# A change to a kernel

A Trainium2 kernel in raw Bass. Each change is traced through the code before it is run; then its result is given, and at the end why.

## The inputs

From the reference program:

~~~python
kernel_name = 'mk_conv_seq_d4_conv_nhwc768_r2_ee526c'
~~~

The reference program's inputs, by name, type and shape:

~~~text
x: float32 [2, 64, 64, 384]
L0_conv_w1: float32 [2, 8, 48, 48]
L0_conv_b1: float32 [2, 8, 48]
L0_conv_w2: float32 [2, 8, 48, 48]
L0_conv_b2: float32 [2, 8, 48]
L1_conv_ln1_g: float32 [384]
L1_conv_ln1_b: float32 [384]
L1_conv_ln2_g: float32 [384]
L1_conv_ln2_b: float32 [384]
L1_conv_w1: float32 [2, 8, 48, 48]
L1_conv_b1: float32 [2, 8, 48]
L1_conv_w2: float32 [2, 8, 48, 48]
L1_conv_b2: float32 [2, 8, 48]
L1_conv_mlp_w1: float32 [384, 1536]
L1_conv_mlp_b1: float32 [1536]
L1_conv_mlp_w2: float32 [1536, 384]
L1_conv_mlp_b2: float32 [384]
L2_conv_w1r: float32 [48, 48]
L2_conv_w1i: float32 [48, 48]
L2_conv_b1: float32 [48, 2]
L2_conv_w2r: float32 [48, 48]
L2_conv_w2i: float32 [48, 48]
L2_conv_b2: float32 [48, 2]
L3_conv_w1: float32 [8, 48, 48, 2]
L3_conv_b1: float32 [8, 48, 2]
L3_conv_w2: float32 [8, 48, 48, 2]
L3_conv_b2: float32 [8, 48, 2]
~~~

## The kernel

This version passes the check below. Parts that the changes do not touch are left out, as marked.

~~~python
from contextlib import ExitStack
import concourse.bass as bass
from concourse import mybir
ALU = mybir.AluOpType
ACT = mybir.ActivationFunctionType
F32 = mybir.dt.float32
F32R = mybir.dt.float32r
P = 128
BATCH, SIDE, CHANNELS = 2, 64, 384
BLOCKS, BLOCK = 8, 48
PAIR = 2 * BLOCK
PAIRS = CHANNELS // PAIR
HALF = SIDE // 2
# ... lines 14 to 24 left out
LAYERS = 4
SPAN = BATCH * HALF
CHAN = 8
CHUNKS = BLOCK // CHAN
TWINS = CHUNKS // 2
PIECES = ((0, 0), (0, 1), (1, 1), (1, 0))
ROWCHUNK = 8
ROWCHUNKS = SIDE // ROWCHUNK
PARTS = 4
PART_ROWS = SIDE // PARTS
COLS = 8
RING = CHUNKS
AHEAD = 3
STATS = PAIRS + 1
# ... lines 39 to 45 stand in the diff
W_COLS = BIAS + 1
MINUS = ROWS
READY_SECOND = MINUS + BLOCK
READY_BIAS = READY_SECOND + PAIR
W_ALL = READY_BIAS + 1
W_STEPS = 6
class Layer:
    def __init__(self, index, kh, forward, inverse, act, shrink, norm):
# ... lines 54 to 61 stand in the diff
        self.n = len(sizes)
        self.f1_at = [0, 3, 6] if self.full else [0, 1, 2]
        self.centre_at = [0, 0, 1, 2, 2, 3]
        self.f5_at = [2, 3, 4, 5, 6, 7] if self.full else [1, 1, 2, 2, 3, 3]
    def column(self, slot):
        if slot >= SPAN:
            return slot - SPAN, C_D2B
        return slot, C_D2A if slot < BATCH else C_D2
LAYER = [Layer(0, SIDE, 1.0, 1.0 / SIDE, ACT.Relu, True, False),
         Layer(1, HALF, 1.0 / SIDE, 1.0, ACT.Gelu, False, True),
         Layer(2, SIDE, 1.0 / SIDE, 1.0, ACT.Relu, True, False),
         Layer(3, SIDE, 1.0 / SIDE, 1.0, ACT.Relu, True, False)]
SEGMENTS = [(0, BLOCKS), (BLOCKS, 2 * BLOCKS), (2 * BLOCKS, 4 * BLOCKS)]
UNITS = LAYERS * PAIRS
def layer_of(g):
    return LAYER[g // BLOCKS]
# ... lines 78 to 97 stand in the diff
    return unit % 3 if unit < 2 * PAIRS else (unit - 2 * PAIRS) % 3
def uses_before(unit):
# ... lines 100 to 109 stand in the diff
    return sum(TWINS * (2 if leads(n) else 4) for n in range(g)) + k * (2 if leads(g) else 4)
def z_shared_before(g, k=0):
    return sum(2 * TWINS for n in range(g) if leads(n)) + (2 * k if leads(g) else 0)
def at_slot(order, t):
    return [k for k, slot in enumerate(order) if slot == t]
def iterate(engine, count, body):
    body(0, False)
    with engine.Fori(1, count - 1) as i:
        body(i, False)
    body(count - 1, True)
# ... lines 120 to 124 left out
def build(nc, x, consts, spectral, lncols, ln1, cols, w1, w2, b2, out):
    with ExitStack() as ctx:
        def sb(name, shape):
            return ctx.enter_context(nc.sbuf_tensor(name, shape, F32))
        def sbr(name, shape):
            return ctx.enter_context(nc.sbuf_tensor(name, shape, F32R))
        def sem(name):
            return ctx.enter_context(nc.semaphore(name))
        after = [nc.dram_tensor(f"after_{n}", (BATCH, SIDE * SIDE, CHANNELS), F32).ap() for n in range(4)]
        layer_in = [x, after[0], after[2], after[3]]
        layer_out = [after[0], after[1], after[3], out]
        const = sb("const", [P, C_COLS])
        lnrow = sb("lnrow", [P, 2, CHANNELS])
# ... lines 138 to 150 left out
        with ExitStack() as scope:
            def sb(name, shape, dtype=F32):
                return scope.enter_context(nc.sbuf_tensor(name, shape, dtype))
            xs.extend([sb("xs1", [P, SIDE, PAIR]), sb("xs2", [P, SIDE, PAIR])])
            with nc.sbuf_tensor("wraw", [P, WPART], F32) as wraw:
                pass
# ... lines 157 to 163 stand in the diff
            v = sb("v", [P, 2, SIDE, BLOCK])
            wstage = sb("wstage", [P, 2, 2, W_COLS])
            w = [sb(f"w{n}", [P, 2, W_ALL]) for n in range(2)]
        with ExitStack() as scope:
            def sb(name, shape, dtype=F32):
                return scope.enter_context(nc.sbuf_tensor(name, shape, dtype))
# ... lines 170 to 180 left out
            sb("rest2", [P, SIDE * STATS * 6 + RING * CHAN * SIDE - 2 * 4 * CHANNELS - KC * TOKENS])
            with nc.sbuf_tensor("w2raw", [P, KC * HIDDEN], F32) as w2raw:
                pass
            w2l = sb("w2l", [P, KC * HIDDEN], F32R)
            w2h = sb("w2h", [P, KC * HIDDEN], F32R)
            gl = sb("gl", [P, 4, TOKENS], F32R)
            xh = sb("xh", [P, 2, 4, CHANNELS])
            mth[0] = sb("mth0", [P, KC, TOKENS], F32R)
# ... lines 189 to 196 stand in the diff
        s_first, s_second, s_const, s_wts = sem("s_first"), sem("s_second"), sem("s_const"), sem("s_wts")
        x_loaded = [sem(f"x_loaded{n}") for n in range(3)]
        stored = [sem(f"stored{n}") for n in range(3)]
        x_first = sem("x_first")
        w_loaded, w_ready = [sem("w_loaded0"), sem("w_loaded1")], sem("w_ready")
        f1_done, f2_done, m1_done, m2_done = sem("f1_done"), sem("f2_done"), sem("m1_done"), sem("m2_done")
        f5_done, f6_done = sem("f5_done"), sem("f6_done")
# ... lines 204 to 212 stand in the diff
        w1_loaded, w1_low = sem("w1_loaded"), sem("w1_low")
        w2_loaded, w2_high, w2_low = sem("w2_loaded"), sem("w2_high"), sem("w2_low")
        m_loaded = [sem("m_loaded0"), sem("m_loaded1")]
        m_stored = [sem("m_stored0"), sem("m_stored1")]
        st2_done, mv2_ready, rs2_step, rstd2_ready = sem("st2_done"), sem("mv2_ready"), sem("rs2_step"), sem("rstd2_ready")
        xh_ready, skip_ready = sem("xh_ready"), sem("skip_ready")
        head_copied, tail_copied = sem("head_copied"), sem("tail_copied")
        turned, mt_ready, mt_high, mt_low = sem("turned"), sem("mt_ready"), sem("mt_high"), sem("mt_low")
        mm1_done, g_ready, g_high, g_low = sem("mm1_done"), sem("g_ready"), sem("g_high"), sem("g_low")
        mm2_done, om_ready = sem("mm2_done"), sem("om_ready")
        def basis(col, width=P):
            return const[:, col:col + width]
        ident = basis(C_ID)
# ... lines 226 to 230 left out
        def residual(g, first, rows):
            n = g % 2
            return xs[buffer_of(g // 2)][:, first:first + rows, n * BLOCK:(n + 1) * BLOCK]
        def spectrum_piece(g, k, j, a, banks):
            first = 2 * k * CHAN + j
            to = z[a * SIDE:(a + 1) * SIDE, g % 2, :, first:first + 2 * CHAN - 1:2]
            data = ps[j * SIDE:(j + 1) * SIDE, banks[0]:banks[1] + 1, :]
# ... lines 238 to 244 left out
        block = ctx.enter_context(nc.Block())
        @block.sync
        def _(sp):
            def load_weights(unit):
                layer, i = unit // PAIRS, unit % PAIRS
                if unit >= 2:
                    sp.wait_ge(w_ready, W_STEPS * (unit - 1))
# ... lines 252 to 254 left out
            def load_rows(unit, b, part, rows=PART_ROWS):
                first = part * PART_ROWS
                sp.dma_start(xs[buffer_of(unit)][b * SIDE:(b + 1) * SIDE, first:first + rows, :],
                             image(layer_in[unit // PAIRS], b, first, rows, unit)
                             ).then_inc(x_loaded[buffer_of(unit)], 16)
            def load_tile(r, n):
                for b in range(BATCH):
                    sp.dma_start(xm[b * SIDE:(b + 1) * SIDE, r], tile_view(after[1], b, n)).then_inc(m_loaded[r], 16)
            def load_unit(unit):
                for part in range(PARTS):
                    for b in range(BATCH):
# ... lines 266 to 272 stand in the diff
                                                         part * PART_ROWS:(part + 1) * PART_ROWS, :]
                                     ).then_inc(stored[buffer_of(unit)], 16)
                    if unit == 2 * PAIRS - 1 and part == 1:
                        sp.wait_ge(stored[buffer_of(unit)], LOADS * uses_before(unit) + 2 * 16 * BATCH)
                        load_tile(1, 1)
            def wait_stored(unit):
                sp.wait_ge(stored[buffer_of(unit)], LOADS * (uses_before(unit) + 1))
            def split_loads():
                for m in range(WPARTS):
                    if m:
                        sp.wait_ge(wpart_high, m)
                    sp.dma_start(wraw[:, :], w1[m // 2 * P:(m // 2 + 1) * P, m % 2 * WPART:(m % 2 + 1) * WPART]
                                 ).then_inc(wpart_loaded, 16)
            def units(first, last):
                load_weights(first + 2)
                for unit in range(first, last):
                    if unit == 2 * PAIRS - 1:
# ... lines 290 to 294 left out
                        sp.wait_ge(f2_done, groups_before(2 * BLOCKS))
# ... lines 296 to 300 left out
                    if unit == 2 * PAIRS - 3:
# ... lines 302 to 304 left out
                        sp.dma_start(b2row[:, :], b2.partition_broadcast(P)).then_inc(s_wts, 16)
                    elif unit + 3 < last:
                        wait_stored(unit)
                        if unit < PAIRS:
                            sp.wait_ge(st_done, SIDE * (unit + 1 if unit < PAIRS - 1 else STATS))
                        load_unit(unit + 3)
            def token_mlp_moves():
                wait_stored(2 * PAIRS - 1)
                def body(i, last):
                    for r in range(2):
                        if last and r == 1:
                            sp.wait_ge(m_stored[0], 16 * BATCH * TILES // 2)
                            sp.wait_ge(m_stored[1], 16 * BATCH * (TILES // 2 - 1))
# ... lines 318 to 320 left out
                        sp.wait_ge(om_ready, 4 * (r + 1) + i * 8)
# ... lines 322 to 327 left out
                sp.wait_ge(m_stored[1], 16 * BATCH * TILES // 2)
                sp.wait_ge(tail_copied, 1)
            sp.dma_start(const[:, 0:C_D2], consts[:, 0:C_D2]).then_inc(s_first, 16)
# ... lines 331 to 333 left out
            sp.dma_start(const[:, C_D2:C_ID], consts[:, C_D2:C_ID]).then_inc(s_second, 16)
# ... lines 335 to 338 left out
            sp.dma_start(const[:, C_ID:], consts[:, C_ID:]).then_inc(s_const, 16)
# ... lines 340 to 344 left out
            sp.dma_start(lncol[:, :, :], lncols).then_inc(s_wts, 16)
            sp.dma_start(colp[:, :], cols).then_inc(s_wts, 16)
# ... lines 347 to 355 left out
        def _(pe):
            def f1(g, k):
                L = layer_of(g)
                chunk = CHUNKS * g + 2 * k + 1
                if L.norm and g == BLOCKS:
                    pe.wait_ge(rows_ready, SIDE)
                elif L.norm:
                    pe.wait_ge(xn_ready, chunk - CHUNKS * (BLOCKS + 1) + 1)
                else:
                    pe.wait_ge(xt_ready, chunk + 1 - (CHUNKS * BLOCKS if L.index > 1 else 0))
                free = z_before(g, k - 1 if leads(g) and k == TWINS - 1 else k)
                shared = z_shared_before(g, k - 1 if k == TWINS - 1 else 0)
                if free:
                    pe.wait_ge(z_ready, free)
                if shared:
# ... lines 371 to 377 stand in the diff
                        rows = slice(b * SIDE, (b + 1) * SIDE)
                        for j in range(2):
                            mm = pe.matmul(ps[j * SIDE:(j + 1) * SIDE, banks[b], c * SPAN:(c + 1) * SPAN],
                                           xn[rows, slot, first + j, :], const[rows, C_D1:C_D1 + SPAN],
                                           start=True, stop=True)
                mm.then_inc(f1_done, 1)
            def f2(g, t):
                L = layer_of(g)
                if t == 0:
                    pe.wait_ge(z_ready, z_before(g + 1))
                    if leads(g):
                        pe.wait_ge(z_shared, z_shared_before(g + 1))
# ... lines 390 to 392 left out
                start, size = L.groups[t]
                for n in range(size):
                    slot, col = L.column(start + n)
                    for a in range(2):
                        mm = pe.matmul(ps[a * SIDE:a * SIDE + BLOCK, F2_BANK, n * L.kh:(n + 1) * L.kh],
                                       z[:, g % 2, slot, :], basis(col + a * SIDE, L.kh), start=True, stop=True)
                mm.then_inc(f2_done, 1)
            def m1(g, t):
                L = layer_of(g)
# ... lines 402 to 404 left out
                n = groups_before(g) + t
                pe.wait_ge(zf_ready, n + 1)
                width = L.groups[t][1] * L.kh
                for rows in (slice(0, SIDE), slice(SIDE, ROWS)):
                    mm = pe.matmul(ps[rows, M1_BANK, 0:width], w[unit % 2][0:MIX, g % 2, rows],
                                   zf[0:MIX, n % 2, 0:width], start=True, stop=True)
                mm.then_inc(m1_done, 1)
            def m2(g, t):
# ... lines 413 to 421 stand in the diff
                    for c in range(size):
                        col = READY_SECOND if start + c < SPAN else MINUS
                        for a in range(2):
                            for k in (0, HALF):
                                mm = pe.matmul(ps[a * SIDE + k:a * SIDE + k + HALF, bank, c * BLOCK:(c + 1) * BLOCK],
                                               h[0:ROWS, n % 2, c * SIDE + k:c * SIDE + k + HALF],
                                               mix[0:ROWS, g % 2, col + a * BLOCK:col + (a + 1) * BLOCK],
# ... lines 429 to 442 stand in the diff
                n = CHUNKS * g + k
# ... lines 444 to 462 stand in the diff
                if k == 0:
# ... lines 464 to 476 stand in the diff
                for g in range(first, last):
                    L = layer_of(g)
                    for t in range(L.n):
                        if t:
                            m1(g, t - 1)
                        elif g > first:
                            m1(g - 1, layer_of(g - 1).n - 1)
# ... lines 484 to 500 stand in the diff
                            f5(g - 1, k)
                        if t:
                            m2(g, t - 1)
                        elif g > first:
                            m2(g - 1, layer_of(g - 1).n - 1)
                g = last - 1
                m1(g, layer_of(g).n - 1)
                for k in range(L.first_rows, 4):
                    f6(g - 1, k)
                m2(g, layer_of(g).n - 1)
                f6(g - 1, 4)
# ... lines 512 to 517 left out
            def turn(r, i, k):
# ... lines 519 to 522 left out
                for j in range(4):
                    mm = pe.transpose(ps[:, TURN_BANKS[k % 2], j * P:(j + 1) * P],
                                      xh[:, r, j, k * P:(k + 1) * P], ident)
                mm.then_inc(turned, 1)
            def token_mlp():
                def first(r, i, n):
# ... lines 529 to 534 left out
                    for k in range(KC):
                        at = slice(k * HIDDEN + n * P, k * HIDDEN + (n + 1) * P)
                        for m, (a, b) in enumerate([(w1h, mth), (w1h, mtl), (w1l, mth)]):
                            mm = pe.matmul(ps[:, MM1_BANKS[n % 2], :], a[:, at], b[r][:, k, :],
                                           start=k == 0 and m == 0, stop=k == KC - 1 and m == 2)
                    mm.then_inc(mm1_done, 1)
                def second(r, i, n):
# ... lines 542 to 547 left out
                    for j in range(4):
                        part = slice(j * P, (j + 1) * P)
                        for m, (a, b) in enumerate([(gh, w2h), (gh, w2l), (gl, w2h)]):
                            mm = pe.matmul(ps[:, MM2_BANKS[j], 0:CHANNELS], a[:, n % 4, part], b[:, at],
                                           start=n == 0 and m == 0, stop=n == HC - 1 and m == 2)
                        if n == HC - 1:
                            mm.then_inc(mm2_done, 1)
# ... lines 555 to 575 left out
        def _(act):
            def f1(g, k, pieces):
                act.wait_ge(f1_done, TWINS * g + k + 1)
                banks = LEAD_BANKS[k] if leads(g) else F1_BANKS
                for j, a in pieces:
                    to, data = spectrum_piece(g, k, j, a, banks)
                    act.activation(to, data, ACT.Copy, scale=layer_of(g).forward).then_inc(z_ready, 1)
            def normalise_row(r):
                if r == 0:
                    act.wait_ge(f1_done, TWINS * BLOCKS)
                    act.wait_ge(x_loaded[buffer_of(PAIRS)], LOADS * (uses_before(PAIRS) + 1))
                if r % ROWCHUNK == 0:
                    act.wait_ge(rstd_ready, r // ROWCHUNK + 1)
                act.activation(xn[:, :, :, r], xs[buffer_of(PAIRS)][:, r, 0:BLOCK].rearrange("p (k c) -> p k c", c=CHAN),
                               ACT.Identity, scale=rstd[:, r:r + 1], bias=shift[:, r:r + 1]).then_inc(rows_ready, 1)
            def f2(g, t):
                L = layer_of(g)
# ... lines 593 to 595 left out
                to, data = zf[0:MIX, n % 2, 0:width], ps[0:MIX, F2_BANK, 0:width]
                if not L.norm:
                    act.activation(to, data, ACT.Copy).then_inc(zf_ready, 1)
                    return
                block = g - BLOCKS
                if g == BLOCKS and t == 0:
                    act.wait_ge(s_wts, 48)
                    act.wait_ge(col_ready, 1)
# ... lines 604 to 606 left out
                else:
                    done.then_inc(zf_part, 1)
                    act.wait_ge(zf_part, block + 1)
                    step = slice(0, BATCH * L.kh, L.kh)
                    act.activation(zf[0:BLOCK, n % 2, step], ps[0:BLOCK, F2_BANK, step], ACT.Identity,
                                   scale=lncol[0:BLOCK, 0, block:block + 1],
                                   bias=lncol[0:BLOCK, 1, block:block + 1]).then_inc(zf_ready, 1)
            def m1(g, t):
                L = layer_of(g)
                n = groups_before(g) + t
                act.wait_ge(m1_done, n + 1)
                width = L.groups[t][1] * L.kh
                act.activation(h[0:ROWS, n % 2, 0:width], ps[0:ROWS, M1_BANK, 0:width],
                               L.act, bias=w[g // 2 % 2][0:ROWS, g % 2, READY_BIAS:W_ALL]).then_inc(h_ready, 1)
# ... lines 621 to 633 stand in the diff
                    act.wait_ge(f6_done, ROWCHUNKS * (g - 1))
                act.activation(v[:, g % 2, :, k * CHAN:(k + 1) * CHAN],
                               ps[:, bank, :].rearrange("p (c h) -> p h c", h=SIDE), ACT.Copy,
                               scale=layer_of(g).inverse).then_inc(v_ready, 1)
            def split(m):
                act.wait_ge(wpart_loaded, 16 * (m + 1))
                act.activation(w1h[:, m * WPART:(m + 1) * WPART], wraw[:, :], ACT.Copy).then_inc(wpart_high, 1)
            def spectral(first, last):
                if LAYER[first // BLOCKS].norm:
# ... lines 643 to 646 left out
                for g in range(first, last):
                    L = layer_of(g)
# ... lines 649 to 697 left out
            def token_mlp():
                def first(r, i, n):
                    act.wait_ge(mm1_done, HC * r + n + 1 + i * (2 * HC))
                    wait_past(act, g_low, HC * r + n - 1 + i * (2 * HC))
                    act.activation(g[:, n % 2, :], ps[:, MM1_BANKS[n % 2], :], ACT.Gelu,
                                   bias=colp[:, n:n + 1]).then_inc(g_ready, 1)
                    act.wait_ge(g_ready, HC * r + n + 1 + i * (2 * HC))
                    act.activation(gh[:, n % 4, :], g[:, n % 2, :], ACT.Copy).then_inc(g_high, 1)
# ... lines 706 to 708 left out
                        if 0 <= t - TURN_AT < KC and following:
                            turn(*following, t - TURN_AT)
                def body(i, last):
                    tile(0, i, (1, i))
                    tile(1, i, None if last else (0, i + 1))
# ... lines 714 to 720 stand in the diff
                for n in range(HC // 2):
                    split_second(n)
                for k in range(KC):
                    turn(0, 0, k)
                for n in range(HC // 2, HC):
# ... lines 726 to 728 left out
                act.activation(xs[buffer_of(2 * PAIRS)][:, SIDE - 4:, :], om[:, 1, :, 0:PAIR],
                               ACT.Copy).then_inc(tail_copied, 1)
# ... lines 731 to 734 left out
        @block.vector
        def _(dve):
            def f1(g, k):
                dve.wait_ge(f1_done, TWINS * g + k + 1)
                for j, a in PIECES[2:4]:
                    to, data = spectrum_piece(g, k, j, a, LEAD_BANKS[k])
# ... lines 741 to 783 stand in the diff
                        data = xs[buffer_of(g // 2)][:, r, :]
                        if last:
                            data = data[:, g % 2 * BLOCK:(g % 2 + 1) * BLOCK]
                        dve.bn_stats(st[:, r, g - PAIRS + 1 if last else g // 2, :], data).then_inc(st_done, 1)
                    if g == BLOCKS - 1:
                        dve.wait_ge(st_done, (STATS - 1) * SIDE + (k + 1) * ROWCHUNK)
                        for r in range(k * ROWCHUNK, (k + 1) * ROWCHUNK):
                            dve.bn_aggr(mv[:, r, :], st[:, r].rearrange("p a b -> p (a b)")).then_inc(mv_ready, 1)
            def centre(n):
                g, k = BLOCKS + n // CHUNKS, n % CHUNKS
                unit = g // 2
                if n == CHUNKS:
                    dve.wait_ge(mv_ready, SIDE)
                    dve.wait_ge(rstd_ready, ROWCHUNKS)
# ... lines 798 to 801 left out
                to = xn[:, n % RING]
                mean = mv[:, :, 0].unsqueeze(1).to_broadcast([P, CHAN, SIDE])
                dve.tensor_tensor(to, channels(g, k), mean, ALU.subtract).then_inc(centred, 1)
                dve.wait_ge(centred, n - CHUNKS + 1)
                dve.tensor_tensor(to, to, rstd[:, :].unsqueeze(1).to_broadcast([P, CHAN, SIDE]),
                                  ALU.mult).then_inc(xn_ready, 1)
# ... lines 808 to 814 left out
            def spectral(first, last):
                norm = LAYER[first // BLOCKS].norm
                for k in range(TWINS):
                    f1(first, k)
                if norm:
                    for n in range(CHUNKS, CHUNKS + AHEAD):
                        centre(n)
                for g in range(first, last):
                    L = layer_of(g)
                    for t in range(L.n):
# ... lines 825 to 835 stand in the diff
                        if t:
                            m2(g, t - 1)
                        elif g > first:
                            m2(g - 1, layer_of(g - 1).n - 1)
                        if norm:
                            n = 2 * (L.n * (g - last + 2) + t) - L.n
# ... lines 842 to 844 left out
                g = last - 1
                for k in range(L.first_rows, 4):
                    f6(g - 1, k)
                m2(g, layer_of(g).n - 1)
# ... lines 849 to 865 left out
            def normalise(r, i):
                dve.wait_ge(mv2_ready, 4 * (r + 1) + i * 8)
                dve.wait_ge(rstd2_ready, r + 1 + i * 2)
                for j in range(4):
                    dve.tensor_scalar(xh[:, r, j, :], xm[:, r, j, :], mv2[:, r, j, 0:1], rstd2[:, r, j:j + 1],
                                      ALU.subtract, ALU.mult).then_inc(xh_ready, 1)
# ... lines 872 to 883 left out
            def token_mlp():
# ... lines 885 to 888 left out
                def results(r, i):
                    dve.wait_ge(skip_ready, r + 1 + i * 2)
                    wait_past(dve, m_stored[r], i * (16 * BATCH))
                    for j in range(4):
                        dve.wait_ge(mm2_done, 4 * r + j + 1 + i * 8)
                        dve.tensor_tensor(om[:, r, j, :], ps[:, MM2_BANKS[j], 0:CHANNELS], xm[:, r, j, :],
                                          ALU.add).then_inc(om_ready, 1)
# ... lines 896 to 914 left out
            dve.memset(ps[HALF:SIDE, F2_BANK, :], 0.0).then_inc(gap_clear, 1)
# ... lines 916 to 919 left out
            dve.memset(ps[HALF:SIDE, F2_BANK, :], 0.0).then_inc(gap_clear, 1)
            spectral(*SEGMENTS[2])
        @block.gpsimd
        def _(pool):
            pool.memset(power[:, :], -0.5).then_inc(rs_step, 1)
            pool.memset(eps[:, :], LN_EPS).then_inc(rs_step, 1)
            def weights(unit):
                gelu = LAYER[unit // PAIRS].act == ACT.Gelu
                pool.wait_ge(w_loaded[unit % 2], 16 * (unit // 2 + 1))
                if unit >= 2:
                    pool.wait_ge(m2_done, groups_before(2 * unit - 2))
                n = unit % 2
                imag = SECOND + BLOCK
                src, to = wstage[0:MIX, n], w[n][0:MIX]
                one, row = wstage[0:ROWS, n], w[n][0:ROWS]
                minus = const[0:MIX, C_SIGN:C_SIGN + 1].unsqueeze(1).to_broadcast([MIX, 2, SIDE])
                pool.tensor_tensor(to[:, :, 0:SIDE], src[:, :, 0:SIDE], minus, ALU.mult).then_inc(w_ready, 1)
                pool.tensor_copy(to[:, :, SIDE:ROWS], src[:, :, SIDE:ROWS]).then_inc(w_ready, 1)
                real = C_SIGN + (2 if gelu else 1)
                ready_imag = READY_SECOND + BLOCK
                pool.tensor_scalar(row[:, :, READY_SECOND:ready_imag], one[:, :, SECOND:imag], const[0:ROWS, real:real + 1], None,
                                   ALU.mult).then_inc(w_ready, 1)
                if gelu:
                    pool.tensor_scalar(row[:, :, ready_imag:READY_BIAS], one[:, :, imag:BIAS],
                                       const[0:ROWS, C_SIGN + 3:C_SIGN + 4], None, ALU.mult).then_inc(w_ready, 1)
                else:
                    pool.tensor_copy(row[:, :, ready_imag:READY_BIAS], one[:, :, imag:BIAS]).then_inc(w_ready, 1)
                pool.tensor_copy(row[:, :, READY_BIAS:W_ALL], one[:, :, BIAS:W_COLS]).then_inc(w_ready, 1)
                pool.tensor_scalar(row[:, :, MINUS:READY_SECOND], one[:, :, imag:BIAS], const[0:ROWS, C_SIGN + 4:C_SIGN + 5],
                                   None, ALU.mult).then_inc(w_ready, 1)
# ... lines 950 to 962 left out
            def keep(n):
                g, k = BLOCKS + n // CHUNKS, n % CHUNKS
                data, channel = channels(g, k), n * CHAN
                pool.wait_ge(f1_done, TWINS * BLOCKS + n // 2 + 1)
                scale = lnrow[:, 0, channel:channel + CHAN].unsqueeze(2).to_broadcast([P, CHAN, SIDE])
                pool.tensor_tensor(xn[:, n % RING], xn[:, n % RING], scale, ALU.mult).then_inc(gained, 1)
                pool.wait_ge(gained, n + 1)
                pool.tensor_tensor(data, data, xn[:, n % RING], ALU.add).then_inc(sum_ready, 1)
            def root(k):
                at = slice(k * ROWCHUNK, (k + 1) * ROWCHUNK)
                pool.wait_ge(mv_ready, (k + 1) * ROWCHUNK)
                pool.tensor_tensor(rstd[:, at], mv[:, at, 1], eps[:, :].to_broadcast([P, ROWCHUNK]), ALU.add).then_inc(rs_step, 1)
                pool.tensor_scalar(shift[:, at], mv[:, at, 0], -1.0, None, ALU.mult).then_inc(rs_step, 1)
                pool.wait_ge(rs_step, 4 + 3 * k)
                pool.tensor_tensor(rstd[:, at], rstd[:, at], power[:, :].to_broadcast([P, ROWCHUNK]), ALU.pow).then_inc(rs_step, 1)
                pool.wait_ge(rs_step, 5 + 3 * k)
                pool.tensor_tensor(shift[:, at], shift[:, at], rstd[:, at], ALU.mult).then_inc(rstd_ready, 1)
            def token_mlp():
                def root2(r, i):
                    pool.wait_ge(mv2_ready, 4 * (r + 1) + i * 8)
                    pool.tensor_tensor(rstd2[:, r, :], mv2[:, r, :, 1], eps[:, :].to_broadcast([P, 4]), ALU.add).then_inc(rs2_step, 1)
                    pool.wait_ge(rs2_step, r + 1 + i * 2)
                    pool.tensor_tensor(rstd2[:, r, :], rstd2[:, r, :], power[:, :].to_broadcast([P, 4]), ALU.pow).then_inc(rstd2_ready, 1)
                    pool.wait_ge(s_wts, 64)
                    pool.wait_ge(xh_ready, 4 * (r + 1) + i * 8)
                    pool.tensor_tensor(xm[:, r], xm[:, r], b2row[:, :].unsqueeze(1).to_broadcast([P, 4, CHANNELS]),
                                       ALU.add).then_inc(skip_ready, 1)
# ... lines 990 to 992 left out
            def spectral(first, last):
                for g in range(first, last):
                    for k in range(CHUNKS):
                        if layer_of(g).norm:
# ... lines 997 to 999 left out
                    if g % 2 and g > first + 1 and g + 1 < 4 * BLOCKS:
# ... lines 1001 to 1004 left out
                    if g == 1:
                        weights(1)
            spectral(*SEGMENTS[0])
            pool.wait_ge(s_wts, 48)
# ... lines 1009 to 1015 stand in the diff
            spectral(*SEGMENTS[1])
            weights(2 * PAIRS + 1)
            token_mlp()
            pool.wait_ge(om_ready, 4 * TILES)
            spectral(*SEGMENTS[2])
def host_constants():
    import numpy as np
    n, f = np.arange(SIDE), 2 * np.pi / SIDE
    half = np.arange(HALF)
    col = np.stack([np.cos(f * np.outer(n, half)), -np.sin(f * np.outer(n, half))], 1)
    col[:, 1, 0] = (-1.0) ** n
    d1 = np.tile(col.reshape(SIDE, SPAN), (BATCH, 1))
# ... lines 1028 to 1040 stand in the diff
    sign[ONE_ROW, 2:4] = 1 / ONE_GELU
    sign[:, 4] = -1
    return np.concatenate([d1, d2, d2a, d2b, sign, np.eye(P), d5, d5h, d6 / SIDE],
                          1).astype(np.float32)
def pack_spectral(w1, b1, w2, b2, one):
    import numpy as np
    t = np.zeros((BLOCKS, P, W_COLS), np.float32)
    for row in range(2):
        rows = slice(row * SIDE, row * SIDE + BLOCK)
        for to in range(2):
            t[:, rows, to * SIDE:to * SIDE + BLOCK] = w1[row ^ to]
            t[:, rows, SECOND + to * BLOCK:SECOND + (to + 1) * BLOCK] = w2[row ^ to]
# ... lines 1053 to 1059 left out
    for row in range(2):
# ... lines 1061 to 1098 left out
~~~

## The check

Each version is built for the chip and then run in the instruction-level simulator with its race detector on. The run must end, and the outputs must be finite and agree with the reference within bounds. A version can fail by a data race, a semaphore race, a deadlock, NaN or inf, wrong values, a read of memory that it has not written, or a refusal by the build. The simulator fills memory that was never written with NaN and refuses most reads of bytes that still belong to an earlier tile.

## Change 1, to the kernel above

~~~diff
--- before.py
+++ after.py
@@ -39,7 +39,7 @@
 SIGNS = 5
 C_D1 = 0
 C_D2, C_D2A, C_D2B, C_SIGN = [SPAN + P * n for n in range(4)]
-C_ID, C_D5, C_D5H, C_D6, C_COLS = [C_SIGN + SIGNS + P * n for n in range(5)]
+C_ID, C_D5, C_D5H, C_D6, C_COLS = [C_SIGN + SIGNS + P * n for n in (0, 1, 2, 4, 5)]
 ROWS = ONE_ROW + 1
 MIX = SIDE + BLOCK
 SECOND, BIAS = ROWS, ROWS + PAIR
@@ -54,8 +54,7 @@
         self.index, self.kh, self.forward, self.inverse = index, kh, forward, inverse
         self.act, self.shrink, self.norm = act, shrink, norm
         self.full = kh == SIDE
-        self.spread = 1 if self.full else BATCH
-        self.first_rows = 1 if self.full else 0
+        self.first_rows = 2 if self.full else 0
         sizes = [6, 8, 8, 8, 8, 8, 8, 6, 6] if self.full else [16] * 4
         starts = [sum(sizes[:n]) for n in range(len(sizes))]
         self.groups = list(zip(starts, sizes))
@@ -78,20 +77,17 @@
 def groups_before(g):
     return sum(LAYER[n // BLOCKS].n for n in range(g))
 GROUPS = [(g, t) for g in range(LAYERS * BLOCKS) for t in range(LAYER[g // BLOCKS].n)]
-def spread_of(count):
-    return sum(layer_of(g).spread for g, _ in GROUPS[:count])
-def imag_of(count):
-    return sum(BATCH for g, _ in GROUPS[:count] if layer_of(g).norm)
+def full_before(count):
+    return sum(layer_of(g).full for g, _ in GROUPS[:count])
+def norm_before(count):
+    return sum(layer_of(g).norm for g, _ in GROUPS[:count])
 def drains(g, k):
     last = [b for _, b in SEGMENTS if g < b][0]
     return g == last - 1 or g == last - 2 and k >= layer_of(g).first_rows
-ROW_CHUNKS = [(g, k) for g in range(LAYERS * BLOCKS) for k in range(ROWCHUNKS)]
-def row_bank(g, k):
-    return 1 if drains(g, k) and k % 2 else 0
 def rows_to_clear(g, k):
     n = ROWCHUNKS * g + k
-    earlier = [m for m in range(n) if row_bank(*ROW_CHUNKS[m]) == row_bank(g, k)]
-    return earlier[-1] + 1 if earlier else 0
+    two_banks = k and drains(g, k - 1) or not k and drains(g, k)
+    return n - 1 if two_banks else n
 def shrunk_before(g):
     return sum(LAYER[n // BLOCKS].n for n in range(g) if LAYER[n // BLOCKS].shrink)
 def buffer_of(unit):
@@ -100,10 +96,8 @@
     return sum(buffer_of(n) == buffer_of(unit) for n in range(unit))
 def rows_at(g, t):
     if not layer_of(g).full:
-        return [(g - 2, 2 * t), (g - 2, 2 * t + 1)]
-    if t == layer_of(g).n - 1:
-        return [(g - 1, 0)]
-    return [(g - 2, t + 1)] if t < ROWCHUNKS - 1 else []
+        return [(g - 2, 2 * t)]
+    return {0: [(g - 2, 2)], 1: [(g - 2, 4)], 4: [(g - 2, 6)], layer_of(g).n - 1: [(g - 1, 0)]}.get(t, [])
 def leads(g):
     return any(g == first for first, _ in SEGMENTS)
 def z_before(g, k=0):
@@ -157,7 +151,7 @@
             st = sb("st", [P, SIDE, STATS, 6])
             xn = sb("xn", [P, RING, CHAN, SIDE])
             z = sb("z", [P, 2, SPAN, BLOCK])
-            u = sb("u", [P, 2, BLOCK, SPAN + BATCH])
+            u = sb("u", [P, 2, BLOCK, BATCH, HALF + 1])
             zf = sb("zf", [P, 2, COLS * SIDE])
             h = sb("h", [P, 2, COLS * SIDE])
             clamp = sb("clamp", [P, COLS * BLOCK])
@@ -189,8 +183,8 @@
             mtl[0] = sb("mtl0", [P, KC, TOKENS], F32R)
             gh = sb("gh", [P, 4, TOKENS], F32R)
         ps = ctx.enter_context(nc.psum_tensor("ps", [P, 8, 512], F32))
-        F1_BANKS, M2_BANKS, F6_BANKS = (0, 1), (4, 7), (6, 0)
-        F2_BANK, M1_BANK, F5_BANK = 2, 3, 5
+        F1_BANKS, F6_BANKS = (0, 1), (6, 7)
+        F2_BANK, M1_BANK, M2_BANK, F5_BANK = 2, 3, 4, 5
         LAST_BANKS = (F5_BANK, M1_BANK)
         LEAD_BANKS = (F1_BANKS, (6, 7), F1_BANKS)
         TURN_BANKS, MM1_BANKS, MM2_BANKS = (6, 7), (4, 5), (0, 1, 2, 3)
@@ -204,9 +198,9 @@
         z_ready, zf_ready, h_ready = sem("z_ready"), sem("zf_ready"), sem("h_ready")
         clamped, u_ready, v_ready = sem("clamped"), sem("u_ready"), sem("v_ready")
         res_ready, gap_clear, u_clear = sem("res_ready"), sem("gap_clear"), sem("u_clear")
-        u_imag, z_shared = sem("u_imag"), sem("z_shared")
+        u_copied, u_mean, z_shared = sem("u_copied"), sem("u_mean"), sem("z_shared")
         centred, xn_ready, rows_ready, sum_ready = sem("centred"), sem("xn_ready"), sem("rows_ready"), sem("sum_ready")
-        gained, zf_part, u_part, col_ready = sem("gained"), sem("zf_part"), sem("u_part"), sem("col_ready")
+        gained, zf_part, col_ready = sem("gained"), sem("zf_part"), sem("col_ready")
         xt_ready = sem("xt_ready")
         st_done, mv_ready, rs_step, rstd_ready = sem("st_done"), sem("mv_ready"), sem("rs_step"), sem("rstd_ready")
         wpart_loaded, wpart_high = sem("wpart_loaded"), sem("wpart_high")
@@ -266,7 +260,7 @@
                         load_rows(unit, b, part)
             def store_unit(unit):
                 for part in range(PARTS):
-                    sp.wait_ge(res_ready, ROWCHUNKS * (2 * unit + 1) + PART_ROWS // ROWCHUNK * (part + 1))
+                    sp.wait_ge(res_ready, BATCH * (ROWCHUNKS * (2 * unit + 1) + PART_ROWS // ROWCHUNK * (part + 1)))
                     for b in range(BATCH):
                         sp.dma_start(image(layer_out[unit // PAIRS], b, part * PART_ROWS, PART_ROWS, unit),
                                      xs[buffer_of(unit)][b * SIDE:(b + 1) * SIDE,
@@ -371,7 +365,7 @@
                     pe.wait_ge(z_shared, shared)
                 banks = LEAD_BANKS[k] if leads(g) else F1_BANKS
                 if leads(g) and g and k == 1:
-                    pe.wait_ge(res_ready, ROWCHUNKS * g)
+                    pe.wait_ge(res_ready, BATCH * ROWCHUNKS * g)
                 for c in range(CHAN):
                     slot, first = (chunk - 1 + c // (CHAN // 2)) % RING, c % (CHAN // 2) * 2
                     for b in range(BATCH):
@@ -413,9 +407,11 @@
                 L = layer_of(g)
                 n = groups_before(g) + t
                 pe.wait_ge(h_ready, n + 1)
-                if n >= 2:
-                    pe.wait_ge(u_ready, spread_of(n - 1))
-                bank = M2_BANKS[n % 2]
+                if n and layer_of(GROUPS[n - 1][0]).full:
+                    pe.wait_ge(u_ready, full_before(n))
+                elif n:
+                    pe.wait_ge(u_copied, norm_before(n))
+                bank = M2_BANK
                 mix = w[g // 2 % 2]
                 start, size = L.groups[t]
                 if L.full:
@@ -429,14 +425,13 @@
                                                start=True, stop=True)
                     mm.then_inc(m2_done, 1)
                     return
-                if imag_of(n - 1):
-                    pe.wait_ge(u_imag, imag_of(n - 1))
                 for q in range(size // BATCH):
-                    for a in range(2):
-                        col = READY_SECOND + a * BLOCK
-                        mm = pe.matmul(ps[a * SIDE:(a + 1) * SIDE, bank, q * BLOCK:(q + 1) * BLOCK],
-                                       h[0:ROWS, n % 2, q * SIDE:(q + 1) * SIDE],
-                                       mix[0:ROWS, g % 2, col:col + BLOCK], start=True, stop=True)
+                    for b in range(BATCH):
+                        for a in range(2):
+                            col, to = READY_SECOND + a * BLOCK, b * SIDE + a * HALF
+                            mm = pe.matmul(ps[to:to + HALF, bank, q * BLOCK:(q + 1) * BLOCK],
+                                           h[0:ROWS, n % 2, (q * BATCH + b) * HALF:(q * BATCH + b + 1) * HALF],
+                                           mix[0:ROWS, g % 2, col:col + BLOCK], start=True, stop=True)
                 mm.then_inc(m2_done, 1)
             def f5(g, k, bank=F5_BANK, reuse=1):
                 L = layer_of(g)
@@ -444,19 +439,23 @@
                 if k == 0:
                     if g == 0:
                         pe.wait_ge(s_const, 16)
-                    pe.wait_ge(u_ready, spread_of(groups_before(g + 1)))
-                    if L.norm:
-                        pe.wait_ge(u_imag, imag_of(groups_before(g + 1)))
+                    if L.full:
+                        pe.wait_ge(u_ready, full_before(groups_before(g + 1)))
+                    else:
+                        pe.wait_ge(u_copied, norm_before(groups_before(g + 1)))
+                        pe.wait_ge(u_mean, BATCH * (g - BLOCKS + 1))
                     if L.norm and g % BLOCKS < 2:
                         pe.wait_ge(u_clear, 2)
                 if n >= reuse:
                     pe.wait_ge(v_ready, n + 1 - reuse)
                 for c in range(CHAN):
-                    for a in range(2):
-                        mm = pe.matmul(ps[a * SIDE:(a + 1) * SIDE, bank, c * SIDE:(c + 1) * SIDE],
-                                       u[:, g % 2, k * CHAN + c, BATCH * a:BATCH * a + SPAN],
-                                       basis((C_D5 if L.full else C_D5H) + a * SIDE, SIDE),
-                                       start=True, stop=True)
+                    for b in range(BATCH):
+                        for a in range(2):
+                            to = b * SIDE + a * HALF
+                            mm = pe.matmul(ps[to:to + HALF, bank, c * SIDE:(c + 1) * SIDE],
+                                           u[:, g % 2, k * CHAN + c, b if L.full else 0, a:a + HALF],
+                                           basis(C_D5 + a * SIDE if L.full else C_D5H + (b * 2 + a) * SIDE, SIDE),
+                                           start=True, stop=True)
                 mm.then_inc(f5_done, 1)
             def f6(g, k):
                 n = ROWCHUNKS * g + k
@@ -464,13 +463,23 @@
                     pe.wait_ge(v_ready, CHUNKS * (g + 1))
                 clear = rows_to_clear(g, k)
                 if clear:
-                    pe.wait_ge(res_ready, clear)
-                rows = slice(k * ROWCHUNK, (k + 1) * ROWCHUNK)
-                for a in range(2):
-                    mm = pe.matmul(ps[a * SIDE:(a + 1) * SIDE, F6_BANKS[row_bank(g, k)], 0:ROWCHUNK * BLOCK],
-                                   basis(C_D6 + a * SIDE, SIDE), v[:, g % 2, rows, :].rearrange("p h c -> p (h c)"),
-                                   start=True, stop=True)
-                mm.then_inc(f6_done, 1)
+                    pe.wait_ge(res_ready, BATCH * clear)
+                if drains(g, k):
+                    rows = slice(k * ROWCHUNK, (k + 1) * ROWCHUNK)
+                    for b in range(BATCH):
+                        mm = pe.matmul(ps[b * SIDE:(b + 1) * SIDE, F6_BANKS[k % 2], 0:ROWCHUNK * BLOCK],
+                                       basis(C_D6 + b * SIDE, SIDE), v[:, g % 2, rows, :].rearrange("p h c -> p (h c)"),
+                                       start=True, stop=True)
+                    mm.then_inc(f6_done, 1)
+                    return
+                for c in range(2):
+                    rows = slice((k + c) * ROWCHUNK, (k + c + 1) * ROWCHUNK)
+                    for b in range(BATCH):
+                        mine = slice(b * SIDE, (b + 1) * SIDE)
+                        mm = pe.matmul(ps[c * SIDE:(c + 1) * SIDE, F6_BANKS[b], 0:ROWCHUNK * BLOCK],
+                                       const[mine, C_D6 + b * SIDE:C_D6 + (b + 1) * SIDE],
+                                       v[mine, g % 2, rows, :].rearrange("p h c -> p (h c)"), start=True, stop=True)
+                mm.then_inc(f6_done, 2)
             def spectral(first, last):
                 for k in range(TWINS):
                     f1(first, k)
@@ -484,17 +493,17 @@
                         rows = [r for r in rows_at(g, t) if r[0] >= first]
                         ahead = at_slot(L.f1_at, t) if g + 1 < last else []
                         behind = at_slot(L.f5_at, t) if g > first else []
-                        for r in rows[0:1]:
-                            f6(*r)
                         f2(g, t)
                         if L.full:
+                            for r in rows:
+                                f6(*r)
                             for k in ahead:
                                 f1(g + 1, k)
                         for k in behind[0:1]:
                             f5(g - 1, k)
-                        for r in rows[1:]:
-                            f6(*r)
                         if not L.full:
+                            for r in rows:
+                                f6(*r)
                             for k in ahead:
                                 f1(g + 1, k)
                         for k in behind[1:]:
@@ -621,13 +630,10 @@
             def m2(g, t):
                 L = layer_of(g)
                 act.wait_ge(m2_done, groups_before(g) + t + 1)
-                bank = M2_BANKS[(groups_before(g) + t) % 2]
-                start, size = L.groups[t]
-                for b in range(BATCH):
-                    part = slice(SIDE + b * HALF, SIDE + (b + 1) * HALF)
-                    act.activation(u[HALF:SIDE, g % 2, :, start + b:start + size:BATCH],
-                                   ps[part, bank, 0:size // BATCH * BLOCK].rearrange("p (s c) -> p c s", c=BLOCK),
-                                   ACT.Copy).then_inc(u_imag, 1)
+                start, size = (n // BATCH for n in L.groups[t])
+                act.activation(u[:, g % 2, :, 0, start:start + size],
+                               ps[:, M2_BANK, 0:size * BLOCK].rearrange("p (s c) -> p c s", c=BLOCK),
+                               ACT.Copy).then_inc(u_copied, 1)
             def f5(g, k, bank=F5_BANK):
                 act.wait_ge(f5_done, CHUNKS * g + k + 1)
                 if k == 0 and g >= 2:
@@ -714,7 +720,7 @@
                 def split_second(n):
                     at = slice(n * CHANNELS, (n + 1) * CHANNELS)
                     act.activation(w2h[:, at], w2raw[:, at], ACT.Copy).then_inc(w2_high, 1)
-                act.wait_ge(res_ready, ROWCHUNKS * (2 * BLOCKS - 1) + 1)
+                act.wait_ge(res_ready, BATCH * (ROWCHUNKS * (2 * BLOCKS - 1) + 1))
                 act.activation(xm[:, 0, :, CHANNELS - PAIR:], xs[buffer_of(2 * PAIRS - 1)][:, 0:4, :],
                                ACT.Copy).then_inc(head_copied, 1)
                 act.wait_ge(w2_loaded, 16)
@@ -741,43 +747,52 @@
                     dve.tensor_scalar(to, data, layer_of(g).forward, None, ALU.mult).then_inc(z_shared, 1)
             def m2(g, t):
                 L = layer_of(g)
-                dve.wait_ge(m2_done, groups_before(g) + t + 1)
-                bank = M2_BANKS[(groups_before(g) + t) % 2]
                 start, size = L.groups[t]
                 if L.full:
-                    part, data = clamp[:, 0:size * BLOCK], ps[:, bank, 0:size * BLOCK]
+                    dve.wait_ge(m2_done, groups_before(g) + t + 1)
+                    part, data = clamp[:, 0:size * BLOCK], ps[:, M2_BANK, 0:size * BLOCK]
                     if groups_before(g) + t:
-                        dve.wait_ge(u_ready, spread_of(groups_before(g) + t))
+                        dve.wait_ge(u_ready, full_before(groups_before(g) + t))
                     dve.tensor_scalar(part, data, LAMBDA, -LAMBDA, ALU.min, ALU.max).then_inc(clamped, 1)
                     dve.wait_ge(clamped, shrunk_before(g) + t + 1)
-                    whole, limited = (d.rearrange("p (s c) -> p c s", c=BLOCK) for d in (data, part))
-                    dve.tensor_tensor(u[:, g % 2, :, start:start + size], whole, limited,
+                    whole, limited = (d.rearrange("p (k b c) -> p c b k", b=BATCH, c=BLOCK) for d in (data, part))
+                    first = start // BATCH
+                    dve.tensor_tensor(u[:, g % 2, :, :, first:first + size // BATCH], whole, limited,
                                       ALU.subtract).then_inc(u_ready, 1)
-                    return
-                for b in range(BATCH):
-                    data = ps[b * HALF:(b + 1) * HALF, bank, 0:size // BATCH * BLOCK]
-                    dve.tensor_copy(u[0:HALF, g % 2, :, start + b:start + size:BATCH],
-                                    data.rearrange("p (s c) -> p c s", c=BLOCK)).then_inc(u_ready if t else u_part, 1)
-                if t == 0:
+                elif t == 1:
                     block = g - BLOCKS
                     if block == 0:
                         dve.wait_ge(s_wts, 48)
-                    dve.wait_ge(u_part, BATCH * (block + 1))
-                    mean = u[0:1, g % 2, :, 0:BATCH]
-                    offset = lnrow[0:1, 1, block * BLOCK:(block + 1) * BLOCK].unsqueeze(2).to_broadcast([1, BLOCK, BATCH])
-                    dve.scalar_tensor_tensor(mean, offset, float(SIDE), mean, ALU.mult, ALU.add).then_inc(u_ready, BATCH)
+                    dve.wait_ge(u_copied, norm_before(groups_before(g) + 1))
+                    for b in range(BATCH):
+                        row = slice(b * SIDE, b * SIDE + 1)
+                        mean = u[row, g % 2, :, 0, 0]
+                        dve.scalar_tensor_tensor(mean, lnrow[row, 1, block * BLOCK:(block + 1) * BLOCK], float(SIDE), mean,
+                                                 ALU.mult, ALU.add).then_inc(u_mean, 1)
             def f6(g, k):
                 n = ROWCHUNKS * g + k
                 L = layer_of(g)
                 if L.norm and k == 0:
                     dve.wait_ge(sum_ready, CHUNKS * (g - BLOCKS + 1))
-                dve.wait_ge(f6_done, n + 1)
-                to = residual(g, k * ROWCHUNK, ROWCHUNK)
-                dve.tensor_tensor(to, ps[:, F6_BANKS[row_bank(g, k)], 0:ROWCHUNK * BLOCK].rearrange("p (h c) -> p h c", c=BLOCK),
-                                  to, ALU.add).then_inc(res_ready, 1)
+                if drains(g, k):
+                    dve.wait_ge(f6_done, n + 1)
+                    to = residual(g, k * ROWCHUNK, ROWCHUNK)
+                    data = ps[:, F6_BANKS[k % 2], 0:ROWCHUNK * BLOCK].rearrange("p (h c) -> p h c", c=BLOCK)
+                    dve.tensor_tensor(to, data, to, ALU.add).then_inc(res_ready, BATCH)
+                    statistics_of(g, k)
+                    return
+                dve.wait_ge(f6_done, n + 2)
+                for c in range(2):
+                    for b in range(BATCH):
+                        to = residual(g, (k + c) * ROWCHUNK, ROWCHUNK)[b * SIDE:(b + 1) * SIDE]
+                        data = ps[c * SIDE:(c + 1) * SIDE, F6_BANKS[b], 0:ROWCHUNK * BLOCK]
+                        dve.tensor_tensor(to, data.rearrange("p (h c) -> p h c", c=BLOCK), to, ALU.add).then_inc(res_ready, 1)
+                for c in range(2):
+                    statistics_of(g, k + c)
+            def statistics_of(g, k):
                 last = g >= BLOCKS - 2
-                if L.index == 0 and (g % 2 or last):
-                    dve.wait_ge(res_ready, n + 1)
+                if layer_of(g).index == 0 and (g % 2 or last):
+                    dve.wait_ge(res_ready, BATCH * (ROWCHUNKS * g + k + 1))
                     if g == 1 and k == 0:
                         dve.wait_ge(wpart_high, WPARTS)
                     for r in range(k * ROWCHUNK, (k + 1) * ROWCHUNK):
@@ -825,11 +840,9 @@
                         rows = [r for r in rows_at(g, t) if r[0] >= first]
                         ahead = [CHUNKS * (g + 1 - first) + k + AHEAD for k in at_slot(L.centre_at, t)] if norm else []
                         ahead = [n for n in ahead if n < CHUNKS * (last - first)]
-                        for r in rows[0:1]:
-                            f6(*r)
                         for n in ahead[0:1]:
                             centre(n)
-                        for r in rows[1:]:
+                        for r in rows:
                             f6(*r)
                         for n in ahead[1:]:
                             centre(n)
@@ -1009,7 +1022,7 @@
             pool.tensor_scalar(lncol[:, 1, :], lncol[:, 1, :], float(SIDE), None, ALU.mult).then_inc(col_ready, 1)
             pool.wait_ge(f5_done, CHUNKS * BLOCKS)
             for n in range(2):
-                pool.memset(u[0:SIDE, n, :, SPAN:], 0.0).then_inc(u_clear, 1)
+                pool.memset(u[:, n, :, 0, HALF:], 0.0).then_inc(u_clear, 1)
             for k in range(ROWCHUNKS):
                 root(k)
             weights(PAIRS + 1)
@@ -1028,13 +1041,13 @@
     inv = 2 * col.transpose(1, 2, 0)
     inv[:, 0] /= 2
     inv[1] = np.roll(inv[1], -1, 0)
-    d6 = np.einsum("akw,bd->akbdw", inv, np.eye(BATCH)).reshape(P, P)
+    d6 = np.einsum("akw,bd->bakdw", inv, np.eye(BATCH)).reshape(P, P)
     c, s = np.cos(f * np.outer(n, n)), np.sin(f * np.outer(n, n))
     o = np.zeros((SIDE, SIDE))
     d2 = np.block([[c, -s], [s, c]])
     d2a, d2b = np.block([[c, -s], [o, o]]), np.block([[o, o], [c, -s]])
     d5 = np.block([[c, s], [-s, c]])
-    d5h = np.concatenate([d5[0:HALF], d5[SIDE:SIDE + HALF], np.zeros((SIDE, P))], 0)
+    d5h = np.kron(np.eye(BATCH), np.concatenate([d5[0:HALF], d5[SIDE:SIDE + HALF]], 0))
     sign = np.ones((P, SIGNS))
     sign[SIDE:SIDE + BLOCK, 0] = -1
     sign[SIDE:SIDE + BLOCK, 1:3] = -1
~~~

### Trace

1. The diff, in order.
- Constants: C_D5H becomes 256 columns wide; `const` grows 512 B.
- Layer: `spread` goes; `first_rows` for full layers is 2.
- Helpers: `full_before`, `norm_before`, and a new `rows_to_clear` that returns n or n-1.
- `rows_at`: pair starts only.
- `u` becomes [P, 2, 48, 2, 33].
- Banks: F6 (6, 7), M2 only 4.
- Semaphores: `u_copied`, `u_mean` replace `u_imag`, `u_part`; `res_ready` counts double.
- PE m2, f5, f6: new output partitions; f6 works on pairs outside the drain.
- PE and DVE slot order; ACT m2 one copy; DVE m2, f6 and `statistics_of`.
- Pool memset of `u`, host `d6` and `d5h`.

2. Constants. `C_SIGN + SIGNS + P * n for n in (0, 1, 2, 4, 5)` puts D5H at offset 256 and D6 at 512. `np.kron(np.eye(BATCH), ...)` of a 64x128 block is 128x256, so the concatenation matches. `d6` with rows (b, a, k) and columns (d, w) is block-diagonal in b. The f5 output `to = b * SIDE + a * HALF` gives `v` the same row order. These agree.

3. Sizes. `u` held 66 columns per channel before and holds 2*33 = 66 now. Full layer sizes 6+8*6+6+6 sum to 66, that is 33 pairs, so slice `a:a + HALF` with a=1 reads indices 1..32, all written. In the norm layer, ACT writes 4*8 = 32 slots of b=0, and the pool writes index 32 through `u[:, n, :, 0, HALF:]`; f5 waits `u_clear` 2 for the first two blocks. Nothing unwritten is read. The total for SBUF cannot be formed from the printed lines; the growth is 512 B.

4. Norm m2. The outputs are 32 partitions at 0, 32, 64, 96 of bank 4, legal column tiles sharing one row group. Is the single bank protected? Group n waits `u_copied` at `norm_before(n)` or `u_ready` at `full_before(n)`, chosen by group n-1; each is one increment per group, so the last reader has finished. At g=16 the previous group is norm, which is the ACT copy. Closed between spectral groups by those two waits; the token part's ACT reads of bank 4 before g=16 are covered by m2's `h_ready` wait.

5. `u_mean`. DVE at t=1 waits `u_copied` for the block's t=0 copy and updates partitions 0 and 64, slot 0. `d5h` puts b's zero real row at b*64, so the location is right. f5 waits `BATCH * (g - BLOCKS + 1)`, which is 2 after block 8 and 16 after block 15. The next ACT write to that half of `u` follows m2 of g+2, which PE issues after those f5 reads. Closed.

6. Full m2 on DVE. `"p (k b c) -> p c b k"` and `u[:, g % 2, :, :, first:first + size // BATCH]` both have shape [128, 48, 2, size/2]; one input is PSUM, one SBUF. The RAW on `clamp` is covered by `clamped`.

7. f6 pairs. For b=0 the operands are rows 0-63 and the bank is 6; for b=1 rows 64-127 and bank 7. The Trainium skill's PSUM page reports an error when different row tiles of one tiling mode write one bank and quadrant at the same time; here each row tile has its own bank. DVE waits `f6_done` n+2, and the last matmul adds 2. It then issues four adds in the order (c0,b0) bank 6 partitions 0-63, (c0,b1) bank 7 partitions 0-63, (c1,b0) bank 6 partitions 64-127, (c1,b1) bank 7 partitions 64-127, each adding 1 to `res_ready`.

8. Does `rows_to_clear` wait for all four? For a pair it returns n, giving 2n, which is every earlier add.
   Full segment, last=8: (6,2) has `drains(6,1)` false, so it waits n. (6,3) waits n-1, which covers the previous user of its bank. (7,0) has `drains(7,0)` true, so n-1 covers (6,6) on bank 6, while (6,7) sits on bank 7. All sound.

9. Norm segment, last=16, `first_rows` 0. `drains(14, k)` is true for every k, including 0, whereas block 13 is done in pairs: at g=15, `rows_at` gives (13,0), (13,2), (13,4), (13,6). For f6(14,0): n = 112, `not k and drains(g, k)` is true, and the result is 111. PE waits `res_ready` 222.
   Before pair (13,6), all earlier adds make 2*110 = 220. Its adds bring 221 (c0,b0), 222 (c0,b1), 223 (c1,b0), 224 (c1,b1). At 222 the add (c1,b0), which reads bank 6 partitions 64-127, need not have finished. f6(14,0) takes bank `F6_BANKS[0]` = 6 and its b=1 matmul writes `ps[64:128, 6, ...]`. The n-1 formula assumes the preceding chunk sits on the other bank; here it is half of a pair in both.

10. Does another wait order these two? PE issues f6(13,6) in g=15, t=3, then f5(14,5), m2(15,2), m1(15,3), f6(14,0).
- f6(14,0) waits `v_ready` 90, produced by ACT after `f5_done`; ACT's printed wait there is `f6_done`, a PE signal.
- f5(14) waits `u_mean` 14, produced by DVE m2(14,1) at g=14, t=2, before DVE reaches f6(13,6) at g=15, t=3.
- m2(15,2) waits `h_ready` and `u_copied`, both ACT; m1(15,3) waits `zf_ready`, ACT.
- There is no f1 ahead, since g+1 = last.
  
  None comes from a DVE instruction after (c1,b0). ACT lines 593-595 and 604-606 and PE lines 402-404 are left out; the printed chains do not carry that add's completion. So PE's write and DVE's read of bank 6, partitions 64-127, are unordered. The PSUM page also says a TensorE write and a VectorE read of one bank and quadrant at once collide.

11. Its neighbour f6(14,1): `drains(14,0)` gives n-1 = 112, so 224, and bank 7 is clear. Only (14,0) is short.

12. Other places. Lead f1 with k=1 on banks 6, 7 waits `BATCH * ROWCHUNKS * g`, all earlier adds. The token part's turns follow `xh_ready` from DVE instructions placed after all its f6 adds; VectorE is strict FIFO by the PSUM page. Stores wait 2*(8*(2u+1)+2*(part+1)), complete for both images. `statistics_of` waits the doubled count. ACT's wait for `f6_done` 8*(g-1) is met: f6(g-2,6) is issued at t=4 of block g, before f5(g) at block g+1. No cycle appears.

13. Ranking. Values, addresses and first writes agree. The one fault found is in the norm segment's drain: f6(14,0) waits 222 where 223 is needed. It lacks an ordering on every schedule, whether or not the accesses overlap in time. The forecast is a data race in PSUM bank 6 between the PE write and the DVE read.

Verdict before the run: it fails with a data race (chance of passing: 14 in 100).

### Result

The version failed with a data race.

~~~text
PsumBankConflict: PSUM bank conflict (core 0): PE WRITE(ps) and the earlier DVE READ(ps) both use PSUM bank 6, partitions 64-95, and nothing orders them: the earlier instruction is DVE instruction #860 and engine PE is only synchronized with DVE instructions through #859.
Prior Instruction I-29653 : DVE TensorTensor out=[dt.float32@xs0_set+5424:[[6144, 64], [96, 8], [1, 48]]] in=[dt.float32@ps_set+265216:[[4096, 64], [1, 384]], dt.float32@xs0_set+5424:[[6144, 64], [96, 8], [1, 48]]] op=AluOpType.add  update:S[res_ready]++1
Current Instruction I-11236 :  PE Matmult out=[dt.float32@ps_set+265216:[[4096, 64], [1, 384]]] in=[dt.float32@v_set:[[6144, 128], [1, 384]], dt.float32@const_set+1029:[[1093, 128], [1, 64]]] start_tensor_calc=True stop_tensor_calc=True tile_size=(128, 64) tile_position=(0, 64)  update:S[f6_done]++1
~~~

## Trying a fix

Step 9 found it. Instruction #860, the DVE read of `ps_set+265216` into `xs0_set+5424`, is block 13's (c1,b0) add. The PE write from `const_set+1029` is `f6(14, 0)`, ordered only through #859. `rows_to_clear` must also require that the previous chunk drains singly.

~~~diff
--- before.py
+++ after.py
@@ -87,5 +87,5 @@
 def rows_to_clear(g, k):
     n = ROWCHUNKS * g + k
-    two_banks = k and drains(g, k - 1) or not k and drains(g, k)
+    two_banks = k and drains(g, k - 1) or not k and drains(g, k) and drains(g - 1, ROWCHUNKS - 1)
     return n - 1 if two_banks else n
 def shrunk_before(g):
~~~

For `f6(14, 0)` the new term is false, so the wait becomes 224 and covers all four adds of the pair `(13, 6)`. Chunks `(7, 0)`, `(15, 0)` and `(31, 0)` keep n - 1, because the chunk before each drains singly into bank 7. DVE reaches those adds without needing `f6(14, 0)`, so no cycle arises. The remaining risk is a fault in the token part or the last segment, which the failing run likely had not reached. Chance of passing: 86 in 100.

The patched version passed the check.

The run confirms that 224 orders `f6(14, 0)` behind the whole of pair (13,6), and that no further fault shows in the token part or the last segment; the patched version was not run on a chip. The patch cures the fault. It waits for one add more than bank 6 needs: 223 already covers bank 6, and the last add counted reads bank 7. The pairs and the new layouts stay.

## Why change 1 failed

The rule is that n-1 by itself is sound only when the chunk before used the other bank alone; a pair uses both banks, so the first single chunk after a pair has to wait past n-1 for the last add that reads its bank. Here that add is 223, which a count in whole chunks reaches only with n, that is 224. This follows from the two branches of `f6`. Before the change, `rows_to_clear` looked up the last earlier chunk in the same `row_bank`. It put the undrained (13,7) in `row_bank` 0, so the wait covered it.

The PSUM page says that a TensorE write and a VectorE read on one bank and quadrant at once raise `PSUM_COLLISION` and mostly corrupt the read, so on a chip the sums could come out wrong (not run).

The trace in hindsight. Step 9 decided it, and the message names exactly the pair of accesses it found. Step 10's search for another order rested partly on left-out ACT and PE lines; the message settles that doubt. Step 11's 224 for f6(14,1) agrees with the code. Step 12's account of the token part's turns also leans on partly omitted code; the failing run did not test it, and the patched version's passing run agrees with it. Step 12 also places f6(g-2,6) at t=4 of block g, which holds in the full layers only; in the norm layer it comes at t=3, and for the first two blocks of a later segment in the drain of the segment before, each time still before f5(g), so its conclusion stands.

To carry over. When a change groups some PSUM chunks into pairs spanning two banks while others still alternate banks, recount the release wait at the first chunk after each switch, against the last add that reads that bank.
